# Self-attention loop regrouped to two head pairs per cycle, with probability evacuation shared by the Scalar and Vector engines and a second output bank

A Trainium2 kernel in raw Bass, reviewed for correctness before it was run.

## The reference

~~~python
import numpy as np
import jax
import jax.numpy as jnp
def _softmax(x, axis=-1):
    return jax.nn.softmax(x, axis=axis)
def _gelu(x):
    return jax.nn.gelu(x, approximate=True)
def _silu(x):
    return jax.nn.silu(x)
def _sigmoid(x):
    return jax.nn.sigmoid(x)
def _layernorm(x, axis=-1, eps=1e-05):
    m = jnp.mean(x, axis=axis, keepdims=True)
    v = jnp.var(x, axis=axis, keepdims=True)
    return (x - m) / jnp.sqrt(v + eps)
def _scatter_add(tgt, idx, src, axis=0):
    return tgt.at[idx].add(src)
def _segment_sum(src, seg, n):
    return jax.ops.segment_sum(src, seg, n)
kernel_name = 'mk_decoder_preln_d1_seqx_r8_230709'
def setup_inputs(seed: int=0):
    np.random.seed(seed)
    _w = jnp.asarray
    def _rec_inputs():
        import jax
        import jax.numpy as jnp
        _rk = jax.random.key(seed)
        x = -0.0002928 + 1 * jax.random.normal(jax.random.fold_in(_rk, 1), (2, 256, 128), jnp.float32)
        _lenS = 256 - jax.random.randint(jax.random.fold_in(_rk, 7), (2,), 0, max(1, 256 // 4) + 1, jnp.int32)
        _lenS2 = 512 - jax.random.randint(jax.random.fold_in(_rk, 8), (2,), 0, max(1, 512 // 4) + 1, jnp.int32)
        _ctx_1024P = jax.random.normal(jax.random.fold_in(_rk, 11), (2, 16, 128), jnp.float32)
        _ctx_1024c = jax.random.dirichlet(jax.random.fold_in(_rk, 511), 0.3 * jnp.ones((16,), jnp.float32), (2, 512))
        _ctx_1024t = jnp.einsum('bsk,bkd->bsd', _ctx_1024c, _ctx_1024P)
        _ctx_1024t = _ctx_1024t * jax.lax.rsqrt(jnp.mean(jnp.square(_ctx_1024t)) + 1e-12) * 0.953939
        ctx_1024 = -1.39393e-06 + 0.999914 * (_ctx_1024t + 0.3 * jax.random.normal(jax.random.fold_in(_rk, 611), (2, 512, 128), jnp.float32))
        _validS = jnp.arange(256)[None, :] < _lenS[:, None]
        _validS2 = jnp.arange(512)[None, :] < _lenS2[:, None]
        _causal = jnp.tril(jnp.ones((256, 256), dtype=bool))
        mask_1x1xSxS2_ik1 = jnp.where(jnp.broadcast_to(_validS2[0:1, None, None, :], (1, 1, 256, 512)), 1, 0).astype(jnp.int32)
        return (x, ctx_1024, mask_1x1xSxS2_ik1)
    x, ctx_1024, mask_1x1xSxS2_ik1 = _rec_inputs()
    def _L0_attn_setup():
        import jax, jax.numpy as jnp
        import numpy as np
        NUM_HEADS = 16
        HIDDEN = 128
        ATTN_DIM = 64
        HEAD_OUT = 64
        OUT_DIM = 128
        BATCH, SEQ = (2, 256)
        def _split_heads(y, h):
            b, s, _ = y.shape
            return y.reshape(b, s, h, -1).transpose(0, 2, 1, 3)
        key = jax.random.key(seed)
        ks = jax.random.split(key, 9)
        s_in = 1.0 / np.sqrt(HIDDEN)
        s_o = 1.0 / np.sqrt(NUM_HEADS * HEAD_OUT)
        return {'x': jax.random.normal(ks[0], (BATCH, SEQ, HIDDEN), dtype=jnp.float32), 'Wq': jax.random.uniform(ks[1], (HIDDEN, NUM_HEADS * ATTN_DIM), jnp.float32, -s_in, s_in), 'bq': jax.random.uniform(ks[2], (NUM_HEADS * ATTN_DIM,), jnp.float32, -s_in, s_in), 'Wk': jax.random.uniform(ks[3], (HIDDEN, NUM_HEADS * ATTN_DIM), jnp.float32, -s_in, s_in), 'bk': jax.random.uniform(ks[4], (NUM_HEADS * ATTN_DIM,), jnp.float32, -s_in, s_in), 'Wv': jax.random.uniform(ks[5], (HIDDEN, NUM_HEADS * HEAD_OUT), jnp.float32, -s_in, s_in), 'bv': jax.random.uniform(ks[6], (HIDDEN, NUM_HEADS * HEAD_OUT)[1:], jnp.float32, -s_in, s_in), 'Wo': jax.random.uniform(ks[7], (NUM_HEADS * HEAD_OUT, OUT_DIM), jnp.float32, -s_o, s_o), 'bo': jax.random.uniform(ks[8], (OUT_DIM,), jnp.float32, -s_o, s_o)}
    _L0_attn_all = _L0_attn_setup()
    _L0_attn_in = {k: v for k, v in _L0_attn_all.items() if k in ('Wq', 'bq', 'Wk', 'bk', 'Wv', 'bv', 'Wo', 'bo')}
    del _L0_attn_all
    def _L0_xattn_setup():
        import jax, jax.numpy as jnp
        import numpy as np
        B, S, D, H = (2, 256, 128, 16)
        HD = D // H
        key = jax.random.key(seed)
        ks = jax.random.split(key, 8)
        s = 0.02
        return {'Q': jax.random.normal(ks[0], (B, S, D), jnp.float32), 'K': jax.random.normal(ks[1], (B, S, D), jnp.float32), 'V': jax.random.normal(ks[2], (B, S, D), jnp.float32), 'mask': jax.random.randint(ks[3], (1, 1, S, S), 0, 2, jnp.int32), 'Wq': jax.random.normal(ks[4], (D, D), jnp.float32) * s, 'bq': jnp.zeros((D,), jnp.float32), 'Wk': jax.random.normal(ks[5], (D, D), jnp.float32) * s, 'bk': jnp.zeros((D,), jnp.float32), 'Wv': jax.random.normal(ks[6], (D, D), jnp.float32) * s, 'bv': jnp.zeros((D,), jnp.float32), 'Wo': jax.random.normal(ks[7], (D, D), jnp.float32) * s, 'bo': jnp.zeros((D,), jnp.float32)}
    _L0_xattn_all = _L0_xattn_setup()
    _L0_xattn_in = {k: v for k, v in _L0_xattn_all.items() if k in ('Wq', 'bq', 'Wk', 'bk', 'Wv', 'bv', 'Wo', 'bo')}
    del _L0_xattn_all
    def _L0_ffn_setup():
        import jax, jax.numpy as jnp
        import numpy as np
        B, S, H = (4, 256, 128)
        D = 256
        E = 8
        K = 2
        key = jax.random.key(seed)
        ks = jax.random.split(key, 8)
        w = lambda k, shape: jax.random.normal(k, shape, jnp.float32) * 0.02
        return {'hidden_states': jax.random.normal(ks[0], (B, S, H), jnp.float32), 'gate_w': w(ks[1], (H, E)), 'w_gate': w(ks[2], (E, H, D)), 'w_up': w(ks[3], (E, H, D)), 'w_down': w(ks[4], (E, D, H)), 'ws_gate': w(ks[5], (H, D)), 'ws_up': w(ks[6], (H, D)), 'ws_down': w(ks[7], (D, H))}
    _L0_ffn_all = _L0_ffn_setup()
    _L0_ffn_in = {k: v for k, v in _L0_ffn_all.items() if k in ('gate_w', 'w_gate', 'w_up', 'w_down', 'ws_gate', 'ws_up', 'ws_down')}
    del _L0_ffn_all
    return {'x': x, 'ctx_1024': ctx_1024, 'mask_1x1xSxS2_ik1': mask_1x1xSxS2_ik1, 'L0_attn_Wq': _L0_attn_in['Wq'], 'L0_attn_bq': _L0_attn_in['bq'], 'L0_attn_Wk': _L0_attn_in['Wk'], 'L0_attn_bk': _L0_attn_in['bk'], 'L0_attn_Wv': _L0_attn_in['Wv'], 'L0_attn_bv': _L0_attn_in['bv'], 'L0_attn_Wo': _L0_attn_in['Wo'], 'L0_attn_bo': _L0_attn_in['bo'], 'L0_xattn_Wq': _L0_xattn_in['Wq'], 'L0_xattn_bq': _L0_xattn_in['bq'], 'L0_xattn_Wk': _L0_xattn_in['Wk'], 'L0_xattn_bk': _L0_xattn_in['bk'], 'L0_xattn_Wv': _L0_xattn_in['Wv'], 'L0_xattn_bv': _L0_xattn_in['bv'], 'L0_xattn_Wo': _L0_xattn_in['Wo'], 'L0_xattn_bo': _L0_xattn_in['bo'], 'L0_ffn_gate_w': _L0_ffn_in['gate_w'], 'L0_ffn_w_gate': _L0_ffn_in['w_gate'], 'L0_ffn_w_up': _L0_ffn_in['w_up'], 'L0_ffn_w_down': _L0_ffn_in['w_down'], 'L0_ffn_ws_gate': _L0_ffn_in['ws_gate'], 'L0_ffn_ws_up': _L0_ffn_in['ws_up'], 'L0_ffn_ws_down': _L0_ffn_in['ws_down']}
def reference(x, ctx_1024, mask_1x1xSxS2_ik1, L0_attn_Wq, L0_attn_bq, L0_attn_Wk, L0_attn_bk, L0_attn_Wv, L0_attn_bv, L0_attn_Wo, L0_attn_bo, L0_xattn_Wq, L0_xattn_bq, L0_xattn_Wk, L0_xattn_bk, L0_xattn_Wv, L0_xattn_bv, L0_xattn_Wo, L0_xattn_bo, L0_ffn_gate_w, L0_ffn_w_gate, L0_ffn_w_up, L0_ffn_w_down, L0_ffn_ws_gate, L0_ffn_ws_up, L0_ffn_ws_down):
    import jax
    import jax.numpy as jnp
    def _L0_attn_ref(x, Wq, bq, Wk, bk, Wv, bv, Wo, bo):
        import jax, jax.numpy as jnp
        import numpy as np
        NUM_HEADS = 16
        HIDDEN = 128
        ATTN_DIM = 64
        HEAD_OUT = 64
        OUT_DIM = 128
        BATCH, SEQ = (2, 256)
        def _split_heads(y, h):
            b, s, _ = y.shape
            return y.reshape(b, s, h, -1).transpose(0, 2, 1, 3)
        h = NUM_HEADS
        q = _split_heads(x @ Wq + bq, h)
        k = _split_heads(x @ Wk + bk, h)
        v = _split_heads(x @ Wv + bv, h)
        scale = 1.0 / jnp.sqrt(jnp.float32(ATTN_DIM))
        pattern = jnp.einsum('bhid,bhjd->bhij', k, q) * scale
        prob = jax.nn.softmax(pattern, axis=-2)
        out = jnp.einsum('bhis,bhid->bhsd', prob, v)
        b, _, s, dv = out.shape
        concat = out.transpose(0, 2, 1, 3).reshape(b, s, h * dv)
        return concat @ Wo + bo
    def _L0_xattn_ref(Q, K, V, mask, Wq, bq, Wk, bk, Wv, bv, Wo, bo):
        import jax, jax.numpy as jnp
        import numpy as np
        B, S, D, H = (2, 256, 128, 16)
        HD = D // H
        b = Q.shape[0]
        q = (Q @ Wq + bq).reshape(b, -1, H, HD).transpose(0, 2, 1, 3)
        k = (K @ Wk + bk).reshape(b, -1, H, HD).transpose(0, 2, 1, 3)
        v = (V @ Wv + bv).reshape(b, -1, H, HD).transpose(0, 2, 1, 3)
        scale = jnp.sqrt(jnp.asarray(HD, q.dtype))
        scores = jnp.einsum('bhqd,bhkd->bhqk', q, k) / scale
        scores = jnp.where(mask == 0, -jnp.inf, scores)
        attn = jax.nn.softmax(scores, axis=-1)
        ctx = jnp.einsum('bhqk,bhkd->bhqd', attn, v)
        concat = ctx.transpose(0, 2, 1, 3).reshape(b, -1, H * HD)
        return concat @ Wo + bo
    def _L0_ffn_ref(hidden_states, gate_w, w_gate, w_up, w_down, ws_gate, ws_up, ws_down):
        import jax, jax.numpy as jnp
        import numpy as np
        B, S, H = (4, 256, 128)
        D = 256
        E = 8
        K = 2
        b, s, h = hidden_states.shape
        x = hidden_states.reshape(-1, h)
        scores = jax.nn.softmax(x @ gate_w, axis=-1)
        topk_w, topk_idx = jax.lax.top_k(scores, K)
        topk_w = topk_w / (jnp.sum(topk_w, axis=-1, keepdims=True) + 1e-20)
        onehot = jax.nn.one_hot(topk_idx, E, dtype=x.dtype)
        w_per_expert = jnp.einsum('nke,nk->ne', onehot, topk_w)
        y = jnp.zeros_like(x)
        for e in range(E):
            hid = jax.nn.silu(x @ w_gate[e]) * (x @ w_up[e])
            y = y + w_per_expert[:, e:e + 1] * (hid @ w_down[e])
        shared = jax.nn.silu(x @ ws_gate) * (x @ ws_up) @ ws_down
        return (y + shared).reshape(b, s, h)
    x = x + _L0_attn_ref(_layernorm(x, axis=-1), L0_attn_Wq, L0_attn_bq, L0_attn_Wk, L0_attn_bk, L0_attn_Wv, L0_attn_bv, L0_attn_Wo, L0_attn_bo)
    x = x + _L0_xattn_ref(_layernorm(x, axis=-1), ctx_1024, ctx_1024, mask_1x1xSxS2_ik1, L0_xattn_Wq, L0_xattn_bq, L0_xattn_Wk, L0_xattn_bk, L0_xattn_Wv, L0_xattn_bv, L0_xattn_Wo, L0_xattn_bo)
    x = x + _L0_ffn_ref(_layernorm(x, axis=-1), L0_ffn_gate_w, L0_ffn_w_gate, L0_ffn_w_up, L0_ffn_w_down, L0_ffn_ws_gate, L0_ffn_ws_up, L0_ffn_ws_down)
    return x
_drawn_inputs = setup_inputs
def setup_inputs(seed=0):
    import zlib
    import numpy as np
    out = dict(_drawn_inputs(seed))
    spreads = {'L0_xattn_bq': (0.0, 0.8),
     'L0_xattn_bk': (0.0, 0.8),
     'L0_xattn_bv': (0.0, 0.388),
     'L0_xattn_bo': (0.0, 0.1)}
    factors = {'L0_attn_Wq': 4.736,
     'L0_attn_bq': 8.0,
     'L0_attn_Wk': 4.729,
     'L0_attn_bk': 8.0,
     'L0_attn_bo': 3.016,
     'L0_xattn_Wq': 8.0,
     'L0_xattn_Wk': 8.0,
     'L0_ffn_gate_w': 8.0,
     'L0_ffn_w_gate': 8.0,
     'L0_ffn_w_up': 8.0,
     'L0_ffn_w_down': 8.0,
     'L0_ffn_ws_gate': 6.956,
     'L0_ffn_ws_up': 6.879,
     'L0_ffn_ws_down': 6.906}
    for name, (base, spread) in spreads.items():
        noise = np.random.default_rng([zlib.crc32(name.encode()), seed]).standard_normal(out[name].shape)
        drawn = base * np.exp(spread * noise) if base else spread * noise
        out[name] = jnp.asarray(drawn.astype(out[name].dtype))
    for name, factor in factors.items():
        out[name] = (out[name] * factor).astype(out[name].dtype)
    return out
~~~

## The kernel before

This version passed the check below.

Parts that the change does not touch are left out, as marked.

~~~python
from contextlib import ExitStack
import concourse.bass as bass
from concourse import mybir
F32 = mybir.dt.float32
BF16 = mybir.dt.bfloat16
F32R = mybir.dt.float32r
ALU = mybir.AluOpType
ACT = mybir.ActivationFunctionType
AX = mybir.AxisListType
P = 128
B, S, D = 2, 256, 128
C = S // P
NC_ = B * C
T = B * S
H1, HD1 = 16, 64
NP = H1 // 2
H2, HD2 = 16, 8
SK = 512
KC = SK // P
TK = B * SK
PARTS = 3
KSTACK = PARTS * PARTS * HD2
HG = 4
NG = H2 // HG
CW = P // HG
NE, FF = 8, 256
FC = FF // P
EPS = 1e-5
BIG_PARTS = ((0, 0), (0, 1), (1, 0))
MASKED = 1e30
BANK = 512
SCALE1 = 1.0 / 8.0
SCALE2 = float(HD2) ** -0.5
PT_SLOTS = 8
WARM_UP = 8
PT_BANK, O_BANK, MID_BANK = 4, 6, 7
N_SELF = B * NP
N_CROSS = B * H2
LAG_T, LAG_V = 2, 3
LAST_G = N_SELF + N_CROSS + LAG_T + 1
BETWEEN = {
# ... lines 42 to 62 left out
for k in range(B * NG):
    later = {B * NG - 2: (1, 1, 2, 2), B * NG - 1: (0, 0, 0, 0)}.get(k, (1, 1, 2, 3))
    for kc in range(KC):
        VALUES2.setdefault(HG * (k + 1) + LAG_T + later[kc], []).append((k, kc))
O2_BANK = [O_BANK] * (B * NG - 1) + [MID_BANK]
O_READY = {max(n for n in VALUES2 if (k, KC - 1) in VALUES2[n]) + 1: k for k in range(B * NG)}
SPLIT_N = 5
FFN_G, FFN_EARLY = N_SELF + N_CROSS + 1, 3
LAG_D = 2
N_FFN = B * (NE + 1)
FFN_BETWEEN = {
    1: [("weights", 0, 0)],
    3: [("turn_o2", 1, 0), ("turned_o2", 1, 0)],
    4: [("wo2", 1, 0), ("residual2", 1, 0)],
    5: [("x_hat2", 1, 0)],
    6: [("turn2", 1, 0), ("turned2", 1, 0)],
    7: [("gate", 1, 0)],
    8: [("shift", 1, 0), ("gate_exp", 1, 0)],
    11: [("weights", 1, 0)],
}
WO1 = {p + LAG_V + 1: [(0, p)] for p in range(NP)}
for p in range(NP):
    WO1.setdefault(max(NP + p + LAG_V + 1, 14 + p // 2), []).append((1, p))
def items():
    out = [("kx", 0, "act"), ("kx", 1, "act"), ("x_t", 0, "dve"), ("vx", 0, "act"), ("vx", 1, "act")]
    for p in range(NP):
        out += [("q", p, "act"), ("k", p, "dve")]
    return out
ITEMS = items()
V_BANKS = (7, 4, 5, 6)
V_ITEMS = {g: [(c, half) for c in (2 * g, 2 * g + 1) for half in (0, 1)] for g in range(NC_ // 2)}
def evacuated(j):
    engine = ITEMS[j][2]
    return engine, sum(1 for x in ITEMS[:j + 1] if x[2] == engine)
def index_of(kind, which):
    return [x[:2] for x in ITEMS].index((kind, which))
def build(nc, a, out):
    with ExitStack() as ctx:
        def sb(name, shape, dt=F32):
            return ctx.enter_context(nc.sbuf_tensor(name, shape, dt))
        def retired(name, shape, dt=F32):
            with nc.sbuf_tensor(name, shape, dt) as t:
                return t
        def part_tiles(name, count):
            return [sb(f"{name}_parts{i}", [P, FF], F32R) for i in range(count)]
        def sem(name):
            return ctx.enter_context(nc.semaphore(name))
        ps = ctx.enter_context(nc.psum_tensor("ps", [P, 8, BANK], F32))
# ... lines 111 to 208 left out
        k2_dram = nc.dram_tensor("k2_dram", [PARTS, D, TK], BF16, kind="Internal").ap()
        q2_dram = nc.dram_tensor("q2_dram", [B, PARTS, D, S], BF16, kind="Internal").ap()
        d_x, d_wk2, d_wv2, d_wq2 = map(sem, ("d_x", "d_wk2", "d_wv2", "d_wq2"))
        d_ctx, d_wv1, d_wo1 = map(sem, ("d_ctx", "d_wv1", "d_wo1"))
        d_qk = [[sem(f"d_w{n}1_{half}") for half in range(2)] for n in "qk"]
        d_bias, d_mask, d_bo, d_wo2, d_ffn, d_wd = map(sem, ("d_bias", "d_mask", "d_bo", "d_wo2", "d_ffn", "d_wd"))
        d_kdram, d_kstack, d_out = map(sem, ("d_kdram", "d_kstack", "d_out"))
        d_qdram = [sem(f"d_qdram{b}") for b in range(B)]
        d_qstack = [sem(f"d_qstack{b}") for b in range(B)]
        s_const, s_ident = map(sem, ("s_const", "s_ident"))
        s_dve, s_pool = map(sem, ("s_dve", "s_pool"))
        s_v = sem("s_v")
        s_vev = {0: sem("s_vev_act"), 1: sem("s_vev_dve")}
        s_item = sem("s_item")
        s_ev = {"act": sem("s_ev_act"), "dve": sem("s_ev_dve")}
        s_bq, s_whi, s_qkparts, s_xhi = map(sem, ("s_bq", "s_whi", "s_qkparts", "s_xhi"))
        s_var, s_rstd, s_xhat, s_xhat_ps, s_xhat_t = map(sem, ("s_var", "s_rstd", "s_xhat", "s_xhat_ps", "s_xhat_t"))
        s_kparts, s_qparts, s_maskadd = map(sem, ("s_kparts", "s_qparts", "s_maskadd"))
        s_xbo, s_x1, s_x1bo, s_x2 = map(sem, ("s_xbo", "s_x1", "s_x1bo", "s_x2"))
        s_score1, s_low1, s_exp1, s_rec1, s_norm1 = map(sem, ("s_score1", "s_low1", "s_exp1", "s_rec1", "s_norm1"))
        s_turn1, s_pt1, s_pv1, s_o1 = map(sem, ("s_turn1", "s_pt1", "s_pv1", "s_o1"))
        s_wo, s_q2ps = map(sem, ("s_wo", "s_q2ps"))
        s_v2 = sem("s_v2")
        s_score2, s_low2, s_exp2 = map(sem, ("s_score2", "s_low2", "s_exp2"))
        s_turn2a, s_turn2b, s_pt2a, s_pt2b = map(sem, ("s_turn2a", "s_turn2b", "s_pt2a", "s_pt2b"))
        s_pv2, s_oraw, s_oturn, s_o2 = map(sem, ("s_pv2", "s_oraw", "s_oturn", "s_o2"))
        s_o2turn, s_o2t = map(sem, ("s_o2turn", "s_o2t"))
        s_vparts, s_wparts, s_xparts = map(sem, ("s_vparts", "s_wparts", "s_xparts"))
        s_logit, s_lshift, s_gexp, s_we = map(sem, ("s_logit", "s_lshift", "s_gexp", "s_we"))
        s_g, s_u, s_silu, s_hid, s_y, s_ypart, s_acc = map(sem, (
            "s_g", "s_u", "s_silu", "s_hid", "s_y", "s_ypart", "s_acc"))
        def chunks(ap):
            return ap.rearrange("b (c p) d -> p (b c) d", p=P)
        block = ctx.enter_context(nc.Block())
        @block.sync
        def _(sp):
# ... lines 245 to 268 left out
            for b in range(B):
# ... lines 270 to 276 left out
                if b == 0:
                    sp.wait_ge(s_pv1, N_SELF)
                    load(wd[:, 0:NE, :, :], a["L0_ffn_w_down"].rearrange("e (f r) n -> r e f n", r=P), d_wd)
                    load(wd[:, NE, :, :], a["L0_ffn_ws_down"].rearrange("(f r) n -> r f n", r=P), d_wd)
# ... lines 281 to 286 left out
        def _(pool):
# ... lines 288 to 328 left out
            def split_weights(i):
                which, k = divmod(i, NE + 1)
                e = (k - 1) % (NE + 1)
                if i == 0:
                    pool.wait_ge(d_ffn, 16 * 5)
                    pool.wait_ge(s_score1, 2 * N_SELF)
                    pool.wait_ge(s_pv1, N_SELF)
                    pool.wait_ge(s_wo, B)
                split((wg, wu)[which][:, e, :], [t[:, :] for t in w_parts[which][e]]).then_inc(s_wparts, 1)
# ... lines 338 to 341 left out
            def add_bo2(b):
                pool.wait_ge(s_x1, b + 1)
                for c in range(b * C, (b + 1) * C):
                    nc.gpsimd.tensor_tensor(x1_bo[:, c, :], x1[:, c, :], bo2[:, :], ALU.add).then_inc(s_x1bo, 1)
            def divide1(s):
                for r in range(2):
                    pool.wait_ge(s_rec1, 2 * s + r + 1)
                    pr = prob1[:, s % 3, r, :].rearrange("p (c i) -> p c i", c=C)
                    nc.gpsimd.tensor_tensor(pr, pr, rec1[:, s % 2, r, :].unsqueeze(2).to_broadcast([P, C, S]),
                                            ALU.mult).then_inc(s_norm1, 1)
            for g in range(LAST_G + 2):
                n = g - N_SELF
                if 1 <= g <= N_SELF:
                    divide1(g - 1)
                for kind, b, _ in BETWEEN.get(g, ()):
                    if kind == "residual":
                        reciprocal_std(1 + b, b * C, C)
                        add_bo2(b)
                    elif kind == "residual2":
                        reciprocal_std(3 + b, b * C, C)
                    elif kind == "turned2":
                        split_tokens(b)
                if 0 <= n - SPLIT_N < 2 * (NE + 1):
                    split_weights(n - SPLIT_N)
            reciprocal_std(4, C, C)
            for i in range(N_FFN):
                b, k = divmod(i, NE + 1)
                for kind, row, _ in FFN_BETWEEN.get(i + LAG_D, ()):
                    if kind == "turned2":
                        split_tokens(row)
# ... lines 372 to 378 left out
        def _(act):
            act.dma_start(biases[:, :], a["biases"]).then_inc(d_bias, 16)
            for half in range(2):
                for i, w in enumerate((wq1, wk1)):
                    cols = slice(half * BANK, (half + 1) * BANK)
                    act.dma_start(w[:, cols], a["L0_attn_W" + "qk"[i]][:, cols]).then_inc(d_qk[i][half], 16)
            act.wait_ge(d_bias, 16)
            nc.scalar.mul(bq1_s[:, :], bias1[:, 0, :], -SCALE1).then_inc(s_bq, 1)
            def evacuate(j, kind, which):
                act.wait_ge(s_item, j + 1)
                bank = ps[:, j % 8, :]
                if kind == "kx":
                    ins = nc.scalar.activation(k2_t[:, which * BANK:(which + 1) * BANK], bank, ACT.Identity,
                                               bias=bias2[:, 1:2])
                elif kind == "vx":
# ... lines 394 to 400 left out
                ins.then_inc(s_ev["act"], 1)
            def high_weights(half):
                cols = slice(half * BANK, (half + 1) * BANK)
                for i, w in enumerate((wq1, wk1)):
                    act.wait_ge(d_qk[i][half], 16)
                    nc.scalar.copy(qk_parts[:, i, 0, cols], w[:, cols]).then_inc(s_whi, 1)
            for j, (kind, which, engine) in enumerate(ITEMS):
                if (kind, which) == ("kx", 0):
                    high_weights(0)
                elif kind == "x_t":
                    act.wait_ge(s_item, j + 1)
                    nc.scalar.copy(xv_parts[:, 0, :], ps[:, j % 8, :]).then_inc(s_xhi, 1)
                    high_weights(1)
                if engine == "act":
                    evacuate(j, kind, which)
            def x_hat_evac(k, b):
                act.wait_ge(s_xhat_ps, k)
                nc.scalar.copy(x_hat_t[:, b * S:(b + 1) * S], ps[:, MID_BANK, 0:S]).then_inc(s_xhat_t, 1)
            def between(what):
                kind, b, _ = what
                if kind == "turned":
                    x_hat_evac(1 + b, b)
                elif kind == "turned2":
                    x_hat_evac(3 + b, b)
                elif kind == "turned_o2":
                    act.wait_ge(s_o2turn, b + 1)
                    nc.scalar.copy(o2_t[:, :], ps[:, MID_BANK, S:2 * S]).then_inc(s_o2t, 1)
                elif kind == "gate_exp":
                    act.wait_ge(s_lshift, b + 1)
                    nc.scalar.activation(gate_e[:, b * C:(b + 1) * C, :], logit[:, b * C:(b + 1) * C, :], ACT.Exp
                                         ).then_inc(s_gexp, 1)
            def exp1(s):
                for r in range(2):
                    if s == 1 and r == 1:
                        act.wait_ge(d_kdram, 16)
                    act.wait_ge(s_low1, 2 * s + r + 1)
                    if s >= 2:
                        act.wait_ge(s_rec1, 2 * (s - 2) + r + 1)
                    if s >= 3:
                        act.wait_ge(s_turn1, 2 * (s - 3) + r + 1)
                    for c in range(C):
                        e = nc.scalar.activation(prob1[:, s % 3, r, c * S:(c + 1) * S],
                                                 ps[:, 2 * (s % 2) + r, c * S:(c + 1) * S], ACT.Exp,
                                                 bias=low1[:, s % 2, r, c:c + 1], scale=-1.0,
                                                 accum_out=sum1[:, s % 2, r, c:c + 1])
                    e.then_inc(s_exp1, 1)
            def silu_step(i):
                act.wait_ge(s_g, i + 1)
                if i >= 2:
                    act.wait_ge(s_hid, i - 1)
                nc.scalar.activation(silu[i % 2], ps[:, i % 2, :], ACT.Silu).then_inc(s_silu, 1)
                for what in FFN_BETWEEN.get(i, ()):
                    between(what)
            def values_evac(g):
                for i, (c, half) in enumerate(V_ITEMS[g]):
                    if half == 0:
                        act.wait_ge(s_v, len(V_BANKS) * g + i + 1)
                        nc.scalar.copy(v1[:, c, 0:BANK], ps[:, V_BANKS[i], :]).then_inc(s_vev[0], 1)
            def exp2(n):
                for c in range(C):
                    act.wait_ge(s_low2, C * n + c + 1)
                    if n >= 3 and c == 0:
                        act.wait_ge(s_turn2b, n - 2)
                    nc.scalar.activation(prob2[n % 3][:, c, :], score2[n % 2][:, c, :], ACT.Exp,
                                         bias=low2[:, n % 2, c:c + 1], scale=-1.0).then_inc(s_exp2, 1)
            for g in range(LAST_G + 2):
                n = g - N_SELF
                if g == 0:
                    values_evac(g)
                for what in BETWEEN.get(g, ()):
                    between(what)
                if g < N_SELF:
                    exp1(g)
                if g == 1:
                    values_evac(g)
                if n in O_READY:
                    k = O_READY[n]
                    act.wait_ge(s_pv2, k + 1)
                    if k >= 1:
                        act.wait_ge(s_oturn, k)
                    nc.scalar.copy(o_raw[:, :], ps[:, O2_BANK[k], 0:S]).then_inc(s_oraw, 1)
                if 0 <= n < N_CROSS:
                    exp2(n)
                if 0 <= g - LAG_V < N_SELF:
                    b, p = divmod(g - LAG_V, NP)
                    act.wait_ge(s_pv1, g - LAG_V + 1)
                    nc.scalar.activation(o1_t[:, b, p, :], ps[:, O_BANK, 0:S], ACT.Identity,
                                         bias=bias1[:, 2, p:p + 1]).then_inc(s_o1, 1)
                if 0 <= n - LAG_T < N_CROSS:
                    act.wait_ge(s_turn2b, n - LAG_T + 1)
                    nc.scalar.copy(prob2_t[(n - LAG_T) % PT_SLOTS][:, 2:4, :],
                                   ps[:, PT_BANK + 1, :].rearrange("p (k t) -> p k t", k=2)).then_inc(s_pt2b, 1)
                if FFN_G <= g < FFN_G + FFN_EARLY:
                    silu_step(g - FFN_G)
            for i in range(FFN_EARLY, N_FFN):
                silu_step(i)
        @block.tensor
        def _(pe):
            mm, turn = nc.tensor.matmul, nc.tensor.transpose
            pe.wait_ge(s_ident, 1)
            for _ in range(WARM_UP):
                mm(ps[:, MID_BANK, 0:P], ident[:, :], ident[:, :], start=True, stop=True)
            for j, (kind, which, _) in enumerate(ITEMS):
                bank = ps[:, j % 8, :]
# ... lines 505 to 507 left out
                if kind == "kx":
                    if which == 0:
                        pe.wait_ge(d_wk2, 16)
                        pe.wait_ge(d_ctx, 16)
                    last = mm(bank, wk2[:, :], ctx_t[:, which * BANK:(which + 1) * BANK], start=True, stop=True)
                elif kind == "vx":
                    if which == 0:
                        pe.wait_ge(d_wv2, 16)
                    for c in range(KC):
                        t = (which * KC + c) * P
                        last = mm(bank[:, c * P:(c + 1) * P], ctx_t[:, t:t + P], wv2[:, :], start=True, stop=True)
                elif kind == "x_t":
                    pe.wait_ge(s_xhat, 1)
                    for c in range(NC_):
                        last = turn(bank[:, c * P:(c + 1) * P], x_hat[:, c, :], ident[:, :])
                else:
                    i = "qk".index(kind)
                    if which % (NP // 2) == 0:
                        pe.wait_ge(s_qkparts, 2 * (which // (NP // 2)) + i + 1)
                    if kind == "q" and which == 0:
                        pe.wait_ge(s_ev["dve"], evacuated(index_of("x_t", 0))[1])
# ... lines 529 to 532 left out
            def out_proj1(b, p):
                if p == 0:
                    if b == 0:
                        pe.wait_ge(d_wo1, 16)
                    else:
                        pe.wait_ge(s_qparts, 1)
                pe.wait_ge(s_o1, NP * b + p + 1)
                for c in range(C):
                    last = mm(ps[:, MID_BANK, c * P:(c + 1) * P], o1_t[:, b, p, c * P:(c + 1) * P], wo1[:, p, :],
# ... lines 542 to 570 left out
            def gate(b):
# ... lines 572 to 574 left out
                for c in range(C):
                    t = b * S + c * P
                    last = mm(ps[:, MID_BANK, S + c * NE:S + (c + 1) * NE], x_hat_t[:, t:t + P], gate_w[:, :],
                              start=True, stop=True)
                last.then_inc(s_logit, 1)
            def between(what):
                kind, b, c = what
                if kind == "turn":
                    turn_x_hat(1 + b, b)
# ... lines 584 to 591 left out
                elif kind == "gate":
                    gate(b)
            def scores1(s):
                b, p = divmod(s, NP)
                for r in range(2):
                    if s >= 2:
                        pe.wait_ge(s_exp1, 2 * (s - 2) + r + 1)
                    else:
                        engine, value = evacuated(max(j for j in range(len(ITEMS)) if j % 8 == 2 * s + r))
                        pe.wait_ge(s_ev[engine], value)
                    rows = slice(HD1 * r, HD1 * (r + 1))
                    for c in range(C):
                        last = mm(ps[:, 2 * (s % 2) + r, c * S:(c + 1) * S],
                                  q1_t[rows, p, b * S + c * P:b * S + (c + 1) * P],
                                  k1_t[rows, p, b * S:(b + 1) * S], start=True, stop=True)
                    last.then_inc(s_score1, 1)
            def values1(s):
                b, p = divmod(s, NP)
                pe.wait_ge(s_pt1, 2 * (s + 1))
                if s >= 1:
                    pe.wait_ge(s_o1, s)
                for c in range(C):
                    for r in range(2):
                        h = 2 * p + r
                        last = mm(ps[HD1 * r:HD1 * (r + 1), O_BANK, 0:S],
                                  v1[:, b * C + c, h * HD1:(h + 1) * HD1],
                                  prob1_t[:, s % 2, r, c * S:(c + 1) * S], start=c == 0, stop=c == C - 1)
                last.then_inc(s_pv1, 1)
            def turn1(s):
                for r in range(2):
                    pe.wait_ge(s_norm1, 2 * s + r + 1)
                    if s >= 1:
                        pe.wait_ge(s_pt1, 2 * (s - 1) + r + 1)
                    elif r == 0:
                        pe.wait_ge(s_vev[0], NC_)
                        pe.wait_ge(s_vev[1], NC_)
                    for c in range(C):
                        for i in range(C):
                            last = turn(ps[:, PT_BANK + r, i * S + c * P:i * S + (c + 1) * P],
                                        prob1[:, s % 3, r, c * S + i * P:c * S + (i + 1) * P], ident[:, :])
                    last.then_inc(s_turn1, 1)
            def scores2(n):
                b, h = divmod(n, H2)
                if n == 0:
                    pe.wait_ge(d_kstack, 16 * PARTS * PARTS)
                if h == 0:
                    pe.wait_ge(d_qstack[b], 16 * PARTS)
                for c in range(C):
                    if n >= 2:
                        pe.wait_ge(s_low2, C * (n - 2) + c + 1)
                    else:
                        pe.wait_ge(s_exp1, 2 * (N_SELF - 2 + n) + c + 1)
                    t = b * S + c * P
                    mm(ps[:, 2 * (n % 2) + c, :], q2_stack[:, h, t:t + P],
                       k2_stack[:, h, b * SK:(b + 1) * SK], start=True, stop=True).then_inc(s_score2, 1)
            def values2(k, kc):
                b, hg = divmod(k, NG)
                if kc == 0:
                    pe.wait_ge(s_pt2a, HG * (k + 1))
# ... lines 651 to 653 left out
                    elif k >= 1:
                        pe.wait_ge(s_o2, k)
                    else:
                        pe.wait_ge(s_o1, N_SELF)
                        pe.wait_ge(s_const, 1 + NE)
                        pe.wait_ge(s_v2, B * KC)
                for g in range(HG):
                    last = mm(ps[CW * g:CW * (g + 1), O2_BANK[k], 0:S], v2[:, b * KC + kc, HG * hg + g, :],
                       prob2_t[(HG * k + g) % PT_SLOTS][:, kc, :], start=kc == 0, stop=kc == KC - 1)
                if kc == KC - 1:
                    last.then_inc(s_pv2, 1)
            def turn_outputs2(k):
                pe.wait_ge(s_oraw, k + 1)
                for c in range(C):
                    last = turn(ps[:, O2_BANK[k], S + c * P:S + (c + 1) * P], o_raw[:, c * P:(c + 1) * P], ident[:, :])
                last.then_inc(s_oturn, 1)
            def turn2(n):
                pe.wait_ge(s_exp2, C * (n + 1))
                for half, done, free in ((0, s_turn2a, s_pt2a), (1, s_turn2b, s_pt2b)):
                    if n >= 1:
                        pe.wait_ge(free, n)
                    else:
                        pe.wait_ge(s_pt1, 2 * N_SELF)
                    for k2 in range(2):
                        kc = 2 * half + k2
                        for c in range(C):
                            last = turn(ps[:, PT_BANK + half, k2 * S + c * P:k2 * S + (c + 1) * P],
                                        prob2[n % 3][:, c, kc * P:(kc + 1) * P], ident[:, :])
                    last.then_inc(done, 1)
            def values_of_tokens(g):
                for i, (c, half) in enumerate(V_ITEMS[g]):
                    if g == 0:
                        if i == 0:
                            pe.wait_ge(s_vparts, 1)
                        engine, value = evacuated(max(j for j in range(len(ITEMS)) if j % 8 == V_BANKS[i]))
                        pe.wait_ge(s_ev[engine], value)
                    else:
                        pe.wait_ge(s_vev[half], 2 * (g - 1) + i // 2 + 1)
                    for j, (xi, wi) in enumerate(BIG_PARTS):
                        last = mm(ps[:, V_BANKS[i], :], xv_parts[:, xi, c * P:(c + 1) * P],
                                  wv1_parts[:, wi, half * BANK:(half + 1) * BANK],
                                  start=j == 0, stop=j == len(BIG_PARTS) - 1)
                    last.then_inc(s_v, 1)
            def expert_step(i):
                if i == 0:
                    pe.wait_ge(s_low2, C * N_CROSS)
                if i < N_FFN:
                    b, k = divmod(i, NE + 1)
                    e, rows = (k - 1) % (NE + 1), slice(b * S, (b + 1) * S)
                    if i >= 2:
# ... lines 704 to 708 left out
                    def up(bank, which):
                        for f in range(FC):
                            for j, (wi, xi) in enumerate(BIG_PARTS):
                                last = mm(ps[:, bank, f * S:(f + 1) * S],
                                          w_parts[which][e][wi][:, f * P:(f + 1) * P], x_parts[b][xi][:, :],
                                          start=j == 0, stop=j == len(BIG_PARTS) - 1)
                        return last
                    up(i % 2, 0).then_inc(s_g, 1)
                    if i >= 2:
                        pe.wait_ge(s_hid, i - 1)
                    up(2 + i % 2, 1).then_inc(s_u, 1)
                if i >= LAG_D:
# ... lines 721 to 729 left out
                    for c in range(C):
                        for f in range(FC):
                            last = mm(ps[:, 4 + j % 2, c * P:(c + 1) * P],
                                      hid[j % 3][:, f, c * P:(c + 1) * P], wd[:, e, f, :],
                                      start=f == 0, stop=f == FC - 1)
                    last.then_inc(s_y, 1)
                for what in FFN_BETWEEN.get(i, ()):
                    between(what)
            for g in range(LAST_G + 1):
                n = g - N_SELF
                if g == 0:
                    values_of_tokens(0)
                if g < N_SELF:
                    scores1(g)
                if 1 <= n + 1 < N_CROSS:
                    scores2(n + 1)
                if g >= 1 and g in V_ITEMS:
                    values_of_tokens(g)
                for b, p in WO1.get(g, ()):
                    out_proj1(b, p)
                for what in BETWEEN.get(g, ()):
                    between(what)
                if 0 <= g - LAG_T < N_SELF:
                    turn1(g - LAG_T)
                if 0 <= n - LAG_T < N_CROSS:
                    turn2(n - LAG_T)
                if 0 <= g - LAG_V < N_SELF:
                    values1(g - LAG_V)
                if n + 1 == 0:
                    scores2(0)
                if FFN_G <= g < FFN_G + FFN_EARLY:
                    expert_step(g - FFN_G)
                if n in O_READY:
                    turn_outputs2(O_READY[n])
                for k, kc in VALUES2.get(n, ()):
                    values2(k, kc)
            for i in range(FFN_EARLY, N_FFN + LAG_D):
                expert_step(i)
        @block.vector
        def _(dve):
            chain = [0]
# ... lines 771 to 774 left out
            def statistics(k, src, first, count):
                for c in range(first, first + count):
                    ins = nc.vector.bn_stats(stats[:, c, :], src[:, c, :])
                link(ins)
                for c in range(first, first + count):
                    ins = nc.vector.bn_aggr(mean_var[:, c, :], stats[:, c, :])
                ins.then_inc(s_var, 1)
            def normalise(k, src, first, count):
                dve.wait_ge(s_var, k + 1)
                dve.wait_ge(s_rstd, k + 1)
                for c in range(first, first + count):
                    ins = nc.vector.tensor_scalar(x_hat[:, c, :], src[:, c, :], mean_var[:, c, 0:1],
                                                  rstd[:, c:c + 1], ALU.subtract, ALU.mult)
                ins.then_inc(s_xhat, 1)
# ... lines 789 to 791 left out
            def split(full, rest_, parts):
                link(nc.vector.tensor_copy(parts[:, 0, :], full))
                link(nc.vector.tensor_tensor(rest_, full, parts[:, 0, :], ALU.subtract))
                link(nc.vector.tensor_copy(parts[:, 1, :], rest_))
                return nc.vector.tensor_tensor(parts[:, 2, :], rest_, parts[:, 1, :], ALU.subtract)
            def low_weights(half):
                cols = slice(half * BANK, (half + 1) * BANK)
                for i, w in enumerate((wq1, wk1)):
                    dve.wait_ge(s_whi, 2 * half + i + 1)
                    nc.vector.tensor_tensor(qk_parts[:, i, 1, cols], w[:, cols], qk_parts[:, i, 0, cols].bitcast(F32),
                                            ALU.subtract).then_inc(s_qkparts, 1)
# ... lines 803 to 822 left out
            def residual(k, b, dst, src, done):
# ... lines 824 to 828 left out
                dve.wait_ge(done, b + 1)
            def between(what):
                kind, b, c = what
                if kind == "residual":
# ... lines 833 to 866 left out
            def gate_weights(b):
# ... lines 868 to 887 left out
                link(v.tensor_tensor(w_e[:, cs, :], pick[:, cs, :], wide(0, b), ALU.mult))
            def low_scores1(s):
                for r in range(2):
                    dve.wait_ge(s_score1, 2 * s + r + 1)
# ... lines 892 to 894 left out
            def low_scores2(n):
                for c in range(C):
# ... lines 897 to 899 left out
                    nc.vector.tensor_tensor_reduce(out=score2[n % 2][:, c, :], in0=ps[:, 2 * (n % 2) + c, :],
                                                   in1=mask_add[:, c, :], scale=1.0, scalar=3e38,
                                                   op0=ALU.add, op1=ALU.min, accum_out=low2[:, n % 2, c:c + 1]
                                                   ).then_inc(s_low2, 1)
            def values_evac(g):
                for i, (c, half) in enumerate(V_ITEMS[g]):
                    if half == 1:
                        dve.wait_ge(s_v, len(V_BANKS) * g + i + 1)
                        nc.vector.tensor_copy(v1[:, c, BANK:2 * BANK], ps[:, V_BANKS[i], :]).then_inc(s_vev[1], 1)
            def bank_y(i):
                return ps[:, 4 + i % 2, 0:C * D].rearrange("p (c n) -> p c n", c=C)
            def outputs(i):
                b, k = divmod(i, NE + 1)
                cs = rows_of(b)
                dve.wait_ge(s_y, i + 1)
                if k == 0:
                    v.tensor_tensor(acc[:, cs, :], bank_y(i), x2[:, cs, :], ALU.add).then_inc(s_ypart, 1)
                elif k < NE:
                    if k >= 3:
                        dve.wait_ge(s_acc, b * (NE - 1) + k - 2)
                    v.tensor_tensor(y_part[k % 2], bank_y(i), w_e[:, cs, k - 1:k].to_broadcast([P, C, D]),
                                    ALU.mult).then_inc(s_ypart, 1)
                else:
                    dve.wait_ge(s_acc, (b + 1) * (NE - 1))
                    for c in range(C):
# ... lines 925 to 928 left out
            def hidden_step(i):
                if i < N_FFN:
                    dve.wait_ge(s_silu, i + 1)
                    dve.wait_ge(s_u, i + 1)
                    if i >= 3:
                        dve.wait_ge(s_y, i - 2)
                    v.tensor_tensor(hid[i % 3], silu[i % 2].rearrange("p (f t) -> p f t", f=FC),
                                    ps[:, 2 + i % 2, :].rearrange("p (f t) -> p f t", f=FC), ALU.mult
                                    ).then_inc(s_hid, 1)
                if i >= LAG_D:
                    outputs(i - LAG_D)
                for what in FFN_BETWEEN.get(i, ()):
                    between(what)
            dve.wait_ge(s_maskadd, 1)
            dve.wait_ge(s_const, 1 + NE)
            for g in range(LAST_G + 1):
                n = g - N_SELF
                if 1 <= g <= N_SELF:
                    for r in range(2):
                        dve.wait_ge(s_exp1, 2 * (g - 1) + r + 1)
                        nc.vector.reciprocal(rec1[:, (g - 1) % 2, r, :], sum1[:, (g - 1) % 2, r, :]
                                             ).then_inc(s_rec1, 1)
                if g == 0:
                    values_evac(g)
                if g < N_SELF:
                    low_scores1(g)
                if g == 1:
                    values_evac(g)
                if 0 <= n < N_CROSS:
                    low_scores2(n)
                for what in BETWEEN.get(g, ()):
                    between(what)
                if 0 <= g - LAG_T < N_SELF:
                    for r in range(2):
                        dve.wait_ge(s_turn1, 2 * (g - LAG_T) + r + 1)
                        nc.vector.tensor_copy(prob1_t[:, g % 2, r, :], ps[:, PT_BANK + r, :]).then_inc(s_pt1, 1)
                if 0 <= n - LAG_T < N_CROSS:
                    dve.wait_ge(s_turn2a, n - LAG_T + 1)
                    nc.vector.tensor_copy(prob2_t[(n - LAG_T) % PT_SLOTS][:, 0:2, :],
                                          ps[:, PT_BANK, :].rearrange("p (k t) -> p k t", k=2)).then_inc(s_pt2a, 1)
                if n in O_READY:
                    k = O_READY[n]
                    b, hg = divmod(k, NG)
                    dve.wait_ge(s_oturn, k + 1)
                    o = ps[:, O2_BANK[k], S:2 * S].rearrange("p (c g d) -> p c g d", c=C, g=HG)
                    link(nc.vector.reciprocal(rec2[:, :, :], o[:, :, :, HD2]))
                    nc.vector.tensor_tensor(
                        o2[:, b * C:(b + 1) * C, hg * HG * HD2:(hg + 1) * HG * HD2].rearrange("p c (g d) -> p c g d", g=HG),
                        o[:, :, :, 0:HD2], rec2[:, :, :].unsqueeze(3).to_broadcast([P, C, HG, HD2]), ALU.mult
# ... lines 978 to 982 left out
INPUTS = ["x", "ctx_1024", "mask_1x1xSxS2_ik1", "biases"]
# ... lines 984 to 986 left out
def kernel(**inputs):
# ... lines 988 to 991 left out
    laid = dict(inputs)
    columns = [np.asarray(inputs["L0_attn_" + w]).reshape(NP, P).T for w in ("bq", "bk", "bv")]
    columns += [np.asarray(inputs["L0_xattn_" + w]).reshape(H2, HD2).T.reshape(P, 1) for w in ("bq", "bk")]
    for w in ("L0_xattn_Wq", "L0_xattn_Wk"):
# ... lines 996 to 1000 left out
    for name in INPUTS:
        array = np.ascontiguousarray(laid[name])
        arrays[f"in_{name}"] = array
        aps[name] = nc.dram_tensor(f"in_{name}", array.shape, mybir.dt.from_np(array.dtype), kind="ExternalInput").ap()
    out = nc.dram_tensor("out", (B, S, D), F32, kind="ExternalOutput").ap()
# ... lines 1006 to 1008 left out
~~~

## The change

The self-attention phase now runs in cycles of two head pairs on even `g`, so each engine takes two scores, two exponentials, two transposes and two value products per cycle instead of one per step. One of every four transposed probability blocks moves from the Vector engine to the Scalar engine, counted by a new semaphore `s_pt1a`. Odd head pairs put their value product into the probability bank (`O1_BANK = (O_BANK, PT_BANK)`), so two outputs can wait for evacuation at once. The output projection schedule `WO1` is regrouped to match.

~~~diff
--- before.py
+++ after.py
@@ -79,11 +79,16 @@
     7: [("gate", 1, 0)],
     8: [("shift", 1, 0), ("gate_exp", 1, 0)],
     11: [("weights", 1, 0)],
 }
-WO1 = {p + LAG_V + 1: [(0, p)] for p in range(NP)}
+WO1 = {}
 for p in range(NP):
-    WO1.setdefault(max(NP + p + LAG_V + 1, 14 + p // 2), []).append((1, p))
+    WO1.setdefault(p - p % 2 + 4, []).append((0, p))
+for p in range(NP):
+    WO1.setdefault(max(NP + p - p % 2 + 4, 14 + p // 2), []).append((1, p))
+O1_BANK = (O_BANK, PT_BANK)
+def cycle(g):
+    return g % 2 == 0 and g <= N_SELF
 def items():
     out = [("kx", 0, "act"), ("kx", 1, "act"), ("x_t", 0, "dve"), ("vx", 0, "act"), ("vx", 1, "act")]
     for p in range(NP):
         out += [("q", p, "act"), ("k", p, "dve")]
@@ -225,9 +230,9 @@
         s_var, s_rstd, s_xhat, s_xhat_ps, s_xhat_t = map(sem, ("s_var", "s_rstd", "s_xhat", "s_xhat_ps", "s_xhat_t"))
         s_kparts, s_qparts, s_maskadd = map(sem, ("s_kparts", "s_qparts", "s_maskadd"))
         s_xbo, s_x1, s_x1bo, s_x2 = map(sem, ("s_xbo", "s_x1", "s_x1bo", "s_x2"))
         s_score1, s_low1, s_exp1, s_rec1, s_norm1 = map(sem, ("s_score1", "s_low1", "s_exp1", "s_rec1", "s_norm1"))
-        s_turn1, s_pt1, s_pv1, s_o1 = map(sem, ("s_turn1", "s_pt1", "s_pv1", "s_o1"))
+        s_turn1, s_pt1, s_pt1a, s_pv1, s_o1 = map(sem, ("s_turn1", "s_pt1", "s_pt1a", "s_pv1", "s_o1"))
         s_wo, s_q2ps = map(sem, ("s_wo", "s_q2ps"))
         s_v2 = sem("s_v2")
         s_score2, s_low2, s_exp2 = map(sem, ("s_score2", "s_low2", "s_exp2"))
         s_turn2a, s_turn2b, s_pt2a, s_pt2b = map(sem, ("s_turn2a", "s_turn2b", "s_pt2a", "s_pt2b"))
@@ -350,10 +355,11 @@
                     nc.gpsimd.tensor_tensor(pr, pr, rec1[:, s % 2, r, :].unsqueeze(2).to_broadcast([P, C, S]),
                                             ALU.mult).then_inc(s_norm1, 1)
             for g in range(LAST_G + 2):
                 n = g - N_SELF
-                if 1 <= g <= N_SELF:
-                    divide1(g - 1)
+                if cycle(g) and g < N_SELF:
+                    divide1(g)
+                    divide1(g + 1)
                 for kind, b, _ in BETWEEN.get(g, ()):
                     if kind == "residual":
                         reciprocal_std(1 + b, b * C, C)
                         add_bo2(b)
@@ -443,8 +449,16 @@
                                                  ps[:, 2 * (s % 2) + r, c * S:(c + 1) * S], ACT.Exp,
                                                  bias=low1[:, s % 2, r, c:c + 1], scale=-1.0,
                                                  accum_out=sum1[:, s % 2, r, c:c + 1])
                     e.then_inc(s_exp1, 1)
+            def probs_evac(s, r):
+                act.wait_ge(s_turn1, 2 * s + r + 1)
+                nc.scalar.copy(prob1_t[:, s % 2, r, :], ps[:, PT_BANK + r, :]).then_inc(s_pt1a, 1)
+            def outputs1(s):
+                b, p = divmod(s, NP)
+                act.wait_ge(s_pv1, s + 1)
+                nc.scalar.activation(o1_t[:, b, p, :], ps[:, O1_BANK[s % 2], 0:S], ACT.Identity,
+                                     bias=bias1[:, 2, p:p + 1]).then_inc(s_o1, 1)
             def silu_step(i):
                 act.wait_ge(s_g, i + 1)
                 if i >= 2:
                     act.wait_ge(s_hid, i - 1)
@@ -466,27 +480,33 @@
             for g in range(LAST_G + 2):
                 n = g - N_SELF
                 if g == 0:
                     values_evac(g)
-                for what in BETWEEN.get(g, ()):
-                    between(what)
-                if g < N_SELF:
-                    exp1(g)
-                if g == 1:
-                    values_evac(g)
+                if cycle(g):
+                    if g < N_SELF:
+                        exp1(g)
+                    if g == 0:
+                        values_evac(1)
+                    if g >= 2:
+                        probs_evac(g - 2, 1)
+                    for what in BETWEEN.get(g, ()):
+                        between(what)
+                    if g < N_SELF:
+                        exp1(g + 1)
+                    if g >= 2:
+                        outputs1(g - 2)
+                        outputs1(g - 1)
+                else:
+                    for what in BETWEEN.get(g, ()):
+                        between(what)
                 if n in O_READY:
                     k = O_READY[n]
                     act.wait_ge(s_pv2, k + 1)
                     if k >= 1:
                         act.wait_ge(s_oturn, k)
                     nc.scalar.copy(o_raw[:, :], ps[:, O2_BANK[k], 0:S]).then_inc(s_oraw, 1)
                 if 0 <= n < N_CROSS:
                     exp2(n)
-                if 0 <= g - LAG_V < N_SELF:
-                    b, p = divmod(g - LAG_V, NP)
-                    act.wait_ge(s_pv1, g - LAG_V + 1)
-                    nc.scalar.activation(o1_t[:, b, p, :], ps[:, O_BANK, 0:S], ACT.Identity,
-                                         bias=bias1[:, 2, p:p + 1]).then_inc(s_o1, 1)
                 if 0 <= n - LAG_T < N_CROSS:
                     act.wait_ge(s_turn2b, n - LAG_T + 1)
                     nc.scalar.copy(prob2_t[(n - LAG_T) % PT_SLOTS][:, 2:4, :],
                                    ps[:, PT_BANK + 1, :].rearrange("p (k t) -> p k t", k=2)).then_inc(s_pt2b, 1)
@@ -604,25 +624,35 @@
                         last = mm(ps[:, 2 * (s % 2) + r, c * S:(c + 1) * S],
                                   q1_t[rows, p, b * S + c * P:b * S + (c + 1) * P],
                                   k1_t[rows, p, b * S:(b + 1) * S], start=True, stop=True)
                     last.then_inc(s_score1, 1)
+            def copied_by_dve(s, r):
+                pe.wait_ge(s_pt1, 3 * (s // 2) + 1 + (r + 1) * (s % 2))
+            def copied(s, r):
+                if r == 1 and s % 2 == 0:
+                    pe.wait_ge(s_pt1a, s // 2 + 1)
+                else:
+                    copied_by_dve(s, r)
             def values1(s):
                 b, p = divmod(s, NP)
-                pe.wait_ge(s_pt1, 2 * (s + 1))
-                if s >= 1:
-                    pe.wait_ge(s_o1, s)
+                copied_by_dve(s, 0)
+                copied(s, 1)
+                if s >= 2 and s % 2 == 0:
+                    pe.wait_ge(s_o1, s - 1)
                 for c in range(C):
                     for r in range(2):
                         h = 2 * p + r
-                        last = mm(ps[HD1 * r:HD1 * (r + 1), O_BANK, 0:S],
+                        last = mm(ps[HD1 * r:HD1 * (r + 1), O1_BANK[s % 2], 0:S],
                                   v1[:, b * C + c, h * HD1:(h + 1) * HD1],
                                   prob1_t[:, s % 2, r, c * S:(c + 1) * S], start=c == 0, stop=c == C - 1)
                 last.then_inc(s_pv1, 1)
             def turn1(s):
                 for r in range(2):
                     pe.wait_ge(s_norm1, 2 * s + r + 1)
                     if s >= 1:
-                        pe.wait_ge(s_pt1, 2 * (s - 1) + r + 1)
+                        copied(s - 1, r)
+                        if s % 2 == 0 and r == 0:
+                            pe.wait_ge(s_o1, s)
                     elif r == 0:
                         pe.wait_ge(s_vev[0], NC_)
                         pe.wait_ge(s_vev[1], NC_)
                     for c in range(C):
@@ -672,9 +702,10 @@
                 for half, done, free in ((0, s_turn2a, s_pt2a), (1, s_turn2b, s_pt2b)):
                     if n >= 1:
                         pe.wait_ge(free, n)
                     else:
-                        pe.wait_ge(s_pt1, 2 * N_SELF)
+                        copied(N_SELF - 1, half)
+                        pe.wait_ge(s_o1, N_SELF)
                     for k2 in range(2):
                         kc = 2 * half + k2
                         for c in range(C):
                             last = turn(ps[:, PT_BANK + half, k2 * S + c * P:k2 * S + (c + 1) * P],
@@ -738,24 +769,28 @@
             for g in range(LAST_G + 1):
                 n = g - N_SELF
                 if g == 0:
                     values_of_tokens(0)
-                if g < N_SELF:
+                if cycle(g) and g < N_SELF:
                     scores1(g)
+                    scores1(g + 1)
                 if 1 <= n + 1 < N_CROSS:
                     scores2(n + 1)
-                if g >= 1 and g in V_ITEMS:
-                    values_of_tokens(g)
+                if g == 0:
+                    values_of_tokens(1)
+                if cycle(g) and g >= 2:
+                    turn1(g - 2)
                 for b, p in WO1.get(g, ()):
                     out_proj1(b, p)
                 for what in BETWEEN.get(g, ()):
                     between(what)
-                if 0 <= g - LAG_T < N_SELF:
-                    turn1(g - LAG_T)
+                if cycle(g) and g >= 2:
+                    turn1(g - 1)
                 if 0 <= n - LAG_T < N_CROSS:
                     turn2(n - LAG_T)
-                if 0 <= g - LAG_V < N_SELF:
-                    values1(g - LAG_V)
+                if cycle(g) and g >= 2:
+                    values1(g - 2)
+                    values1(g - 1)
                 if n + 1 == 0:
                     scores2(0)
                 if FFN_G <= g < FFN_G + FFN_EARLY:
                     expert_step(g - FFN_G)
@@ -938,31 +973,39 @@
                 if i >= LAG_D:
                     outputs(i - LAG_D)
                 for what in FFN_BETWEEN.get(i, ()):
                     between(what)
+            def reciprocals1(s):
+                for r in range(2):
+                    dve.wait_ge(s_exp1, 2 * s + r + 1)
+                    nc.vector.reciprocal(rec1[:, s % 2, r, :], sum1[:, s % 2, r, :]).then_inc(s_rec1, 1)
+            def probs_evac(s, r):
+                dve.wait_ge(s_turn1, 2 * s + r + 1)
+                nc.vector.tensor_copy(prob1_t[:, s % 2, r, :], ps[:, PT_BANK + r, :]).then_inc(s_pt1, 1)
             dve.wait_ge(s_maskadd, 1)
             dve.wait_ge(s_const, 1 + NE)
             for g in range(LAST_G + 1):
                 n = g - N_SELF
-                if 1 <= g <= N_SELF:
-                    for r in range(2):
-                        dve.wait_ge(s_exp1, 2 * (g - 1) + r + 1)
-                        nc.vector.reciprocal(rec1[:, (g - 1) % 2, r, :], sum1[:, (g - 1) % 2, r, :]
-                                             ).then_inc(s_rec1, 1)
                 if g == 0:
                     values_evac(g)
-                if g < N_SELF:
+                if cycle(g) and g < N_SELF:
                     low_scores1(g)
-                if g == 1:
-                    values_evac(g)
+                    low_scores1(g + 1)
+                if g == 0:
+                    values_evac(1)
                 if 0 <= n < N_CROSS:
                     low_scores2(n)
+                if cycle(g) and g >= 2:
+                    probs_evac(g - 2, 0)
+                if cycle(g) and g < N_SELF:
+                    reciprocals1(g)
+                if cycle(g) and g >= 2:
+                    probs_evac(g - 1, 0)
+                    probs_evac(g - 1, 1)
                 for what in BETWEEN.get(g, ()):
                     between(what)
-                if 0 <= g - LAG_T < N_SELF:
-                    for r in range(2):
-                        dve.wait_ge(s_turn1, 2 * (g - LAG_T) + r + 1)
-                        nc.vector.tensor_copy(prob1_t[:, g % 2, r, :], ps[:, PT_BANK + r, :]).then_inc(s_pt1, 1)
+                if cycle(g) and g < N_SELF:
+                    reciprocals1(g + 1)
                 if 0 <= n - LAG_T < N_CROSS:
                     dve.wait_ge(s_turn2a, n - LAG_T + 1)
                     nc.vector.tensor_copy(prob2_t[(n - LAG_T) % PT_SLOTS][:, 0:2, :],
                                           ps[:, PT_BANK, :].rearrange("p (k t) -> p k t", k=2)).then_inc(s_pt2a, 1)
~~~

## The check

The check is the build for the chip, then a run in the instruction-level simulator with its race detector on. The run must end, and the outputs must be finite and agree with the reference within bounds. The ways it can end:

A. it passes
B. a data race: two accesses to the same memory (SBUF, PSUM or DRAM) that nothing orders, a PSUM bank conflict among them
C. a semaphore race: a wait that different increments can meet, or an increment or clear that is not ordered with a wait and can change what the wait sees
D. deadlock or hang: instructions wait on each other for ever, whether the build finds the cycle, the simulator stops, or the run times out
E. NaN or inf turns up in an output or on the way
F. wrong values: finite, but they differ from the reference by more than the check allows
G. a read of memory that was never written or still holds another tile's data, or an access out of bounds
H. the build refuses the kernel: no space, an operand or instruction that the hardware rules do not allow, or a check of the builder such as low-precision accumulation
I. the chip stops the program with an error

## The review, before the run

**Counts on the new semaphores (safe).** Per cycle the Vector engine increments `s_pt1` three times, for blocks (s,0), (s+1,0) and (s+1,1) with s even. `copied_by_dve` waits for `3 * (s // 2) + 1 + (r + 1) * (s % 2)`, which gives 1, 2, 3 in the first cycle and 22, 23, 24 in the last. Block (even, 1) is counted by `s_pt1a` and awaited as `s // 2 + 1`. These agree.

**PSUM banks (safe).**
- Bank 4 takes `turn1(s)` r=0 and `values1(odd)`. The odd product waits for `copied_by_dve(s, 0)`.
- The next even transpose waits for `s_o1 >= s`, so both outputs have been read.
- Bank 5 is guarded by `copied(s - 1, 1)`.
- Bank 6 is guarded by `s_o1 >= s - 1`.
- `turn2(0)` waits for the last copies and for `s_o1 >= N_SELF`.
- Banks 0–3 keep their `s_exp1` waits.

**`prob1` and `prob1_t` (safe).** `exp1(s)` waits for `turn1(s-3)`. A copy into `prob1_t` slot s%2 waits for `turn1(s)`, which the Tensor engine issues after `values1(s-2)`.

**`sum1` and `low1` (safe).** `exp1(s)` waits for `s_rec1` of s-2. `low_scores1(s)` follows scores that waited for `s_exp1` of s-2.

**Cycle progress (safe without `BETWEEN`).** In cycle g, `turn1(g-1)` needs the copies of g-2. The Vector engine reaches its copy after `low_scores1(g+1)`, and the Scalar engine reaches its copy after `exp1(g)`. Neither needs `turn1(g-1)`.

**`BETWEEN` (cannot be closed).** Its table is not shown. On even g the Vector engine now runs `between` after `probs_evac(g - 1, 1)`, while the Tensor engine runs `between` before `turn1(g-1)`. A Tensor item that waits for a Vector item of the same even g would deadlock. So would a first `s_qparts` increment placed at g=14, since `out_proj1(1, 0)` precedes `turn1(13)`. The visible `FFN_BETWEEN` puts `x_hat2` one step before `turn2`, which suggests the table avoids this.

**`rec1` (least trusted).** It has two slots, `rec1[:, s % 2, r, :]`. The Vector engine writes it and the Pool engine reads it in `divide1(s)`. The Vector engine never waits for `s_norm1`; only `turn1` does.

Before the change, the ordering came through the copies. The Vector engine copied both halves of s-2, waiting for `s_turn1` up to `2*(s-2)+2`, before it wrote the reciprocals of s. That wait implied both `divide1(s-2)` halves were done.

Now in cycle g the Vector engine runs `probs_evac(g - 2, 0)` and then `reciprocals1(g)`. The half (g-2, 1) went to the Scalar engine. With g=2:
- The Vector engine has seen `s_turn1 >= 1`. That means `turn1(0)` r=0, hence `s_norm1 >= 1`, so only `divide1(0)` r=0 is known to be finished.
- `reciprocals1(2)` r=1 waits for `s_exp1 >= 6`. `exp1(2)` r=1 waited for `s_low1 >= 6` and `s_rec1 >= 2`, and for no transpose, because s < 3.
- It then writes `rec1[:, 0, 1, :]`, which `divide1(0)` r=1 reads on Pool.

No path leads from that Pool read to this write. The Scalar engine's wait for `s_turn1 >= 2` in `probs_evac(0, 1)` comes after `exp1(2)` in its program, so `s_exp1` does not carry it.

For later g, `exp1(g)` r=1 waits only for `turn1(g-3)`, so, leaving aside any order that the `BETWEEN` items may add, the gap repeats in every even cycle up to g=14. Odd s is covered, because both `probs_evac(g - 1, ·)` calls precede `reciprocals1(g + 1)`. Even r=0 is covered by `probs_evac(g - 2, 0)`.

In practice Pool probably finishes long before, so the values should be right. A detector that asks for an ordering should still report it, already at g=2 and ahead of any `BETWEEN` trouble.

**Numerics, shapes, build.** The arithmetic, dtypes and tile shapes are unchanged. The Scalar copy from PSUM to `prob1_t` is legal, and one semaphore is added.

Chances: A 12%, B 69%, C 2%, D 12%, E 1%, F 2%, G 1%, H 1%, I 0%.

Forecast: B

## The result

The version failed with a data race.

~~~text
RaceCondition: Single-core race (core 0)
WRITE(rec1) without proper synchronization with prior op READ(rec1) which is Pool instruction #43, but this WRITE is only synchronized with Pool instructions through #42.
Prior Instruction I-155 :  PL TensorTensor wait:S[s_rec1]>=2 out=[dt.float32@prob1_set+512:[[3072, 128], [1, 512]]] in=[dt.float32@prob1_set+512:[[3072, 128], [1, 512]], dt.float32@rec1_set+2:[[8, 128], [1, 2], [0, 256]]] op=AluOpType.mult  update:S[s_norm1]++1
Current Instruction I-2632 : DVE Reciprocal wait:S[s_exp1]>=6 out=[dt.float32@rec1_set+2:[[8, 128], [1, 2]]] in=[dt.float32@sum1_set+2:[[8, 128], [1, 2]]]  update:S[s_rec1]++1
~~~

## The repair

A later version passed the same check. Against the failing version:

~~~diff
--- before.py
+++ after.py
@@ -971,18 +971,20 @@
                                     ps[:, 2 + i % 2, :].rearrange("p (f t) -> p f t", f=FC), ALU.mult
                                     ).then_inc(s_hid, 1)
                 if i >= LAG_D:
                     outputs(i - LAG_D)
                 for what in FFN_BETWEEN.get(i, ()):
                     between(what)
             def reciprocals1(s):
                 for r in range(2):
                     dve.wait_ge(s_exp1, 2 * s + r + 1)
+                    if s >= 2:
+                        dve.wait_ge(s_norm1, 2 * (s - 2) + r + 1)
                     nc.vector.reciprocal(rec1[:, s % 2, r, :], sum1[:, s % 2, r, :]).then_inc(s_rec1, 1)
             def probs_evac(s, r):
                 dve.wait_ge(s_turn1, 2 * s + r + 1)
                 nc.vector.tensor_copy(prob1_t[:, s % 2, r, :], ps[:, PT_BANK + r, :]).then_inc(s_pt1, 1)
             dve.wait_ge(s_maskadd, 1)
             dve.wait_ge(s_const, 1 + NE)
             for g in range(LAST_G + 1):
                 n = g - N_SELF
                 if g == 0:
~~~

## Why

**The two accesses.** `divide1` waits for `s_rec1` at `2 * s + r + 1`, so the prior instruction, with `wait:S[s_rec1]>=2`, is `divide1(0)` with r=1. It reads `rec1[:, 0, 1, :]`, which is `rec1_set+2`. `reciprocals1` waits for `s_exp1` at `2 * s + r + 1`, so the current instruction, with `wait:S[s_exp1]>=6`, is `reciprocals1(2)` with r=1. It writes `rec1[:, 0, 1, :]` again, because `2 % 2` is 0. The buffer has two slots, and the Vector engine is reusing slot 0 while nothing proves that Pool has finished reading its second half.

**What the Vector engine knows at that write.** In the cycle g=2 it has run `low_scores1(2)`, `low_scores1(3)` and `probs_evac(g - 2, 0)`, and then reaches `reciprocals1(g)`. That copy waited for `s_turn1 >= 1`. The first `s_turn1` increment comes from `turn1(0)` with r=0, which waited for `s_norm1 >= 1`. So the first Pool half is proved finished, and the second half, which raises `s_norm1` to 2, is not. This fits the tool's "only synchronized with Pool instructions through #42", with the unordered read at #43.

**Why `s_exp1` does not help.** The exponential that raises `s_exp1` to 6 is `exp1(2)` with r=1. It waited for `s_low1 >= 6` and `s_rec1 >= 2`, both raised by the Vector engine itself. The wait on `s_turn1` needs `s >= 3`. `probs_evac(g - 2, 1)` on the Scalar engine does wait for `s_turn1 >= 2`, but it stands after `exp1(g)` in that engine's program.

**Why the earlier version was ordered.** There the reciprocals of s ran at the top of step s+1. By then the Vector engine had copied both halves of s-2 at the end of step s, having waited for `s_turn1` up to `2 * (s - 2) + 2`. `turn1` with r=1 had waited for the matching `s_norm1`. The copies therefore carried the ordering for `rec1` without naming it. The change moved one of those copies, (even, 1), to the Scalar engine, and the ordering went with it.

**Which trips.** By the same reading, and leaving aside any order that the unprinted `BETWEEN` items may add between Pool and the Vector engine, every even s from 2 to 14 lacks the order for r=1. `exp1(4)` with r=1, for example, reaches back only to `turn1(1)`. The run stopped at the first report, so the later trips are not run. Odd s is covered: `probs_evac(g - 1, 0)` and `probs_evac(g - 1, 1)` both precede `reciprocals1(g + 1)`. Even s with r=0 is covered by `probs_evac(g - 2, 0)`.

**The repair.** For `s >= 2` it adds `dve.wait_ge(s_norm1, 2 * (s - 2) + r + 1)` before the reciprocal. For s=2, r=1 this is `s_norm1 >= 2`, which `divide1(0)` with r=1 itself raises on completion. Pool performs the divisions in order, so the wait names exactly the read that must end. It is a cure: it orders the real reader before the overwriter. For odd s, and for even s with r=0, the new wait repeats an order that already existed.

The wait closes no cycle. `divide1(s - 2)` itself waits only for `reciprocals1(s - 2)`, which the Vector engine issued a cycle earlier; what stands ahead of it in Pool's program is partly unprinted, and there the passing run is the evidence. The diff holds no other change and the repaired version passed, so the new schedule, its banks and its counts satisfied the check as they stood.

**Not settled.** No run shows by how much Pool is ahead of the overwrite in time, or whether any value came out wrong.

## On a chip

It could do harm: if Pool ran late, probabilities of the second head of a pair could be divided by the sums of the pair two later, and nothing in the printed code would notice. That the order is missing rests on the code and on the Trainium skill's page "Trainium Architecture — The Big Picture", which says the engines run in parallel and synchronise only through semaphores. How often Pool would be that late is shown by nothing here.

## The review in hindsight

The review was right, down to the buffer, the half and the trip. The deciding step was to ask what had ordered `rec1` before the change: "Before the change, the ordering came through the copies." It then counted what was left at g=2: "The Vector engine has seen `s_turn1 >= 1`", hence only `s_norm1 >= 1`. It also closed the other possible path by noting that the Scalar engine's `s_turn1 >= 2` wait stands after `exp1(2)`. The tool's `s_exp1>=6` is the wait the review named; its `s_rec1>=2` is the wait of `divide1(0)` with r=1, the read the review named.

The main rival suspicion, a deadlock over the `BETWEEN` order, was left open because that table is not printed. The repaired version kept that order and passed, so it was unfounded.

## What to carry to other kernels

When work moves from one engine to another, list every wait that moves with it and ask which other buffers that wait was protecting on the old engine. A two-slot buffer with no release wait of its own, such as `rec1` here, may be safe only through a copy that has nothing to do with it. Work out, for the first reuse of the slot, the semaphore value the writer has really seen against the value the last reader raises. A direct wait on the reader's own semaphore does not depend on which engine makes the copies; an order inherited through two other engines can be lost when one of them changes.
